# A change to a kernel

A Trainium2 kernel in raw Bass. Each change is traced through the code before it is run; then its result is given, and at the end why.

## The inputs

From the reference program:

~~~python
kernel_name = 'mk_conv_attn_hybrid_d2_conv_nhwc512_r2_f02397'
~~~

The reference program's inputs, by name, type and shape:

~~~text
x: float32 [8, 56, 56, 256]
L0_conv_W_u: float32 [512, 256]
L0_conv_b_u: float32 [512]
L0_conv_W_v: float32 [512, 256]
L0_conv_b_v: float32 [512]
L0_conv_W_o: float32 [256, 512]
L0_conv_b_o: float32 [256]
L0_conv_rpe_in_w: float32 [256, 2]
L0_conv_rpe_in_b: float32 [256]
L0_conv_rpe_h_w: float32 [3, 256, 256]
L0_conv_rpe_h_b: float32 [3, 256]
L0_conv_rpe_out_w: float32 [512, 256]
L0_conv_rpe_out_b: float32 [512]
L1_attn_W_qkv: float32 [768, 256]
L1_attn_W_proj: float32 [256, 256]
L1_attn_b_proj: float32 [256]
L1_ffn_fc1_w: float32 [1024, 256]
L1_ffn_fc1_b: float32 [1024]
L1_ffn_fc2_w: float32 [128, 1024]
L1_ffn_fc2_b: float32 [128]
~~~

## The kernel

This version passes the check below. Parts that the changes do not touch are left out, as marked.

~~~python
from contextlib import ExitStack
import numpy as np
import concourse.bass as bass
from concourse import mybir
F32 = mybir.dt.float32
ACT = mybir.ActivationFunctionType
ALU = mybir.AluOpType
AX = mybir.AxisListType
BATCH, SIDE, CH = 8, 56, 256
TOKENS = SIDE * SIDE
WIDE = 512
POINTS = 2 * SIDE
# ... lines 13 to 16 left out
HALVES = CH // 128
CHUNK_ROWS = 8
CHUNK = CHUNK_ROWS * SIDE
CHUNKS = TOKENS // CHUNK
TILE = 2 * SIDE
TILES = CHUNK // TILE
# ... lines 23 to 25 left out
HEAD = 32
HIDDEN = 1024
V_SCALE = float((HEAD ** -0.5) * CH // 8)
RMS_EPS = 1e-08
GN_EPS = 1e-05
ATT_EPS = 1e-06
# ... lines 32 to 34 left out
def shape_constants():
# ... lines 36 to 46 left out
    c["col_fwd"] = np.stack([np.concatenate([np.cos(w), np.sin(w)], 0), np.concatenate([-np.sin(w), np.cos(w)], 0)], 1)
    w = angles(tap, full)
    c["col_taps"] = np.stack([np.cos(w), np.sin(w), -np.sin(w)], 1)
    w = angles(full, pos)
    c["col_inv"] = np.stack([np.concatenate([np.cos(w), np.sin(w)], 1), np.concatenate([-np.sin(w), np.cos(w)], 1)], 1) / POINTS
    w = angles(freq, pos)
    weight = np.where((freq == 0) | (freq == SIDE), 1.0, 2.0)[:, None] / POINTS
    edge = np.where((freq == 0) | (freq == SIDE), 0.0, 1.0)[:, None]
    c["row_inv"] = np.concatenate([weight * np.cos(w), -weight * edge * np.sin(w)], 0)
    c["ident"] = np.eye(128)
    c["ones"] = np.ones((128, 128))
# ... lines 58 to 63 stand in the diff
    c["pair_down"] = pair.reshape(HALVES, 128, 128).transpose(1, 0, 2)
    c["pair_up"] = pair.T
    c["pair_tok"] = np.kron(np.eye(SIDE), np.ones((2, 1)))
    at = np.linspace(0.0, 1.0, CH, dtype=np.float32) * np.float32(CH // 2 - 1)
    lo = np.clip(np.floor(at).astype(np.int32), 0, CH // 2 - 2)
    frac = at - lo.astype(np.float32)
    interp = np.zeros((CH, CH // 2), np.float32)
    interp[np.arange(CH), lo] += np.float32(1.0) - frac
    interp[np.arange(CH), lo + 1] += frac
    c["interp"] = interp.reshape(HALVES, 128, 128).transpose(1, 0, 2)
# ... lines 74 to 76 left out
class Tools:
# ... lines 78 to 86 left out
    def sb(self, name, shape):
        return self.phase.enter_context(self.nc.sbuf_tensor(f"{self.tag}_{name}", shape, F32))
    def ps(self, name, shape):
        return self.phase.enter_context(self.nc.psum_tensor(f"{self.tag}_{name}_ps", shape, F32))
    def sem(self, name):
        self.semaphores.append(self.nc.alloc_semaphore(name=f"{self.tag}_{name}"))
        return self.semaphores[-1]
def kernel_rows_phase(nc, d):
    with Tools(nc, "kr") as T:
# ... lines 96 to 114 left out
        consts_in, squared, rectified, rooted, eps_added, inverted, normed = (
            T.sem(n) for n in ("consts_in", "squared", "rectified", "rooted", "eps_added", "inverted", "normed"))
# ... lines 117 to 239 left out
def columns_phase(nc, d):
    with Tools(nc, "co") as T:
# ... lines 242 to 251 left out
        v_ps = [T.ps(f"v{i}", [128, 2 * WIDE]) for i in range(2)]
# ... lines 253 to 255 left out
        consts_in, taps_loaded, taps_mm, spec_ready, fwd_mm, multiplied, combined, inv_mm, y_ready = (T.sem(n) for n in names)
# ... lines 257 to 281 left out
                def step(k, more):
                    if more:
                        sp.wait_ge(taps_mm, k + 1)
                        load_taps(sp, k + 1)
                    for pair in range(PAIRS):
                        if more:
                            sp.wait_ge(fwd_mm, k * BATCH + 2 * pair + 2)
                            load_v(sp, k + 1, pair)
                        sp.wait_ge(y_ready, k * BATCH + 2 * pair + 2)
                        store_y(sp, k, pair)
# ... lines 292 to 346 left out
                def step(k, i, more):
                    for b in range(BATCH):
                        if b == BATCH // 2 and more:
                            spectrum(k + 1, 1 - i)
                        act.wait_ge(inv_mm, k * BATCH + b + 1)
                        if b % 2 == 0:
                            act.wait_ge(y_stored[b // 2], k * 32)
                        nc.scalar.activation(y_out[:, b, :], y_ps[b % 2][:2 * SIDE, :], ACT.Copy).then_inc(y_ready, 1)
# ... lines 355 to 361 left out
                def step(k, i):
                    dve.wait_ge(spec_ready, k + 1)
                    for b in range(BATCH):
                        dve.wait_ge(fwd_mm, k * BATCH + b + 1)
                        dve.wait_ge(combined, k * BATCH + max(b - 1, 0))
                        nc.vector.tensor_tensor(direct[b % 2][:], v_ps[b % 2][:POINTS, :], spec[i][:, :2 * WIDE], ALU.mult)
                        nc.vector.tensor_tensor(cross[b % 2][:], v_ps[b % 2][:POINTS, :], spec[i][:, WIDE:],
                                                ALU.mult).then_inc(multiplied, 1)
# ... lines 370 to 375 left out
                def step(k):
                    for b in range(BATCH):
                        pool.wait_ge(multiplied, k * BATCH + b + 1)
                        pool.wait_ge(inv_mm, k * BATCH + max(b - 1, 0))
                        nc.gpsimd.tensor_tensor(prod[b % 2][:, :WIDE], direct[b % 2][:, :WIDE], direct[b % 2][:, WIDE:], ALU.subtract)
                        nc.gpsimd.tensor_tensor(prod[b % 2][:, WIDE:], cross[b % 2][:, :WIDE], cross[b % 2][:, WIDE:],
                                                ALU.add).then_inc(combined, 1)
# ... lines 383 to 386 left out
def stats_phase(nc, d):
    with Tools(nc, "st") as T:
        ident, group_mean = T.sb("ident", [128, 128]), T.sb("group_mean", [128, 128])
# ... lines 390 to 397 left out
        consts_in, transposed, measured, chain, group_mm, rooted, row_mm, rows_made, rows_stored = (
            T.sem(n) for n in ("consts_in", "transposed", "measured", "chain", "group_mm", "rooted", "row_mm",
                               "rows_made", "rows_stored"))
        seen = T.sem("seen")
        x_loaded = [T.sem(f"x_loaded{i}") for i in range(CHUNKS)]
        LINKS = 8
        with nc.Block() as block:
# ... lines 405 to 415 left out
            def _(pe):
                pe.wait_ge(consts_in, 32)
                with pe.Fori(0, BATCH) as b:
# ... lines 419 to 432 left out
                    for i, col in enumerate((scale, shift)):
                        for h in range(HALVES):
                            at = (i * HALVES + h) * 128
# ... lines 436 to 477 left out
def project_phase(nc, d):
    with Tools(nc, "pr") as T:
        w_v = T.sb("w_v", [128, HALVES, WIDE])
        v_bias = T.sb("v_bias", [TILE, WIDE])
        ident = T.sb("ident", [128, 128])
# ... lines 483 to 494 left out
        v_ps = [T.ps(f"v{i}", [128, 512]) for i in range(2)]
# ... lines 496 to 500 left out
        loaded = [T.sem(f"loaded{u}") for u in range(2)]
# ... lines 502 to 675 left out
def mix_phase(nc, d):
    with Tools(nc, "mx") as T:
# ... lines 678 to 682 left out
        ident = T.sb("ident", [128, 128])
# ... lines 684 to 692 left out
        t1 = [T.sb(f"t1{u}", [TILE, TILES, CH]) for u in range(2)]
# ... lines 694 to 697 left out
        n1_t = [T.sb(f"n1_t{u}", [128, HALVES, CHUNK]) for u in range(2)]
        BLOCKS = WIDE // 128
# ... lines 700 to 721 left out
        with nc.Block() as block:
# ... lines 723 to 795 left out
                def step(before, now, after):
                    if after:
                        gate_mm(*after, range(0, 2))
                    if before:
                        transpose_norm(*before)
                    if after:
                        gate_mm(*after, range(2, BLOCKS))
                    output_mm(*now)
                    if after:
                        inverse_rows(*after)
# ... lines 806 to 836 left out
                def step(before, now, after):
                    if after:
                        gates(*after, range(0, 2))
                    if before:
                        take_norm(*before)
                    if after:
                        gates(*after, range(2, BLOCKS))
                    if before:
                        store_norm(*before)
                    roots(*now)
# ... lines 847 to 854 left out
            def _(dve):
                def mixes(s, u):
# ... lines 857 to 859 left out
                    for c in range(BLOCKS):
                        dve.wait_ge(y_mm, g * BLOCKS + c + 1)
                        nc.vector.tensor_tensor(mixed[u][:, c, :], gate[u][:, c, :], y_ps[c][:, :CHUNK],
                                                ALU.mult).then_inc(mixed_ready, 1)
                def take_norm(s, u):
# ... lines 865 to 867 left out
                    nc.vector.tensor_copy(n1_t[u][:, 1, :], o_ps[1][:, :CHUNK]).then_inc(nt1_ready, 1)
                def residual_norm(s, u):
# ... lines 870 to 872 left out
                    for pair in range(TILES // 2):
                        dve.wait_ge(o_mm, 2 * g + pair + 1)
                        nc.vector.tensor_tensor(t1[u][:, 2 * pair:2 * pair + 2, :],
                                                o_ps[pair][:TILE, :].rearrange("p (t c) -> p t c", t=2),
                                                resid[u][:, 2 * pair:2 * pair + 2, :], ALU.add).then_inc(t1_ready, 1)
# ... lines 878 to 887 left out
                    nc.vector.tensor_scalar(var[u][:], moments[u][:, :, 1], LN_EPS, None, ALU.add).then_inc(var_ready, 1)
                def normalise(s, u):
                    g = 2 * s + u
                    dve.wait_ge(rooted, g + 1)
                    nc.vector.reciprocal(inv[u][:], root[u][:]).then_inc(inverted, 1)
                    dve.wait_ge(inverted, g + 1)
                    nc.vector.scalar_tensor_tensor(out=shift[u][:], in0=moments[u][:, :, 0], scalar=-1.0, in1=inv[u][:],
                                                   op0=ALU.mult, op1=ALU.mult).then_inc(shift_ready, 1)
# ... lines 896 to 901 left out
                def step(before, now, after):
                    if before:
                        take_norm(*before)
                    residual_norm(*now)
                    if after:
                        mixes(*after)
                    normalise(*now)
                mixes(0, 0)
                all_steps(dve, step)
                take_norm(PAIRS - 1, 1)
def attention_phase(nc, d):
    with Tools(nc, "at") as T:
# ... lines 914 to 982 stand in the diff
                        pool.wait_ge(t1_loaded[j % 2], (b * PER_SLOT[j % 2] + j // 2 + 1) * 16)
                        nc.gpsimd.tensor_tensor(t1[j % 2][:], t1[j % 2][:], p_bias[:].unsqueeze(1).to_broadcast([TILE, TILES, CH]),
                                                ALU.add).then_inc(t1_biased, 1)
            @block.tensor
# ... lines 987 to 1207 stand in the diff
        PAIRS_T = CHUNK // 2
        fc1_raw = T.sb("fc1_raw", [128, HALVES, HIDDEN])
        interp = T.sb("interp", [128, HALVES, 128])
        fc1 = T.sb("fc1", [128, HIDDEN])
        fc1_bias = T.sb("fc1_bias", [128, NB])
        fc2 = T.sb("fc2", [128, NB, 128])
        fc2_bias = T.sb("fc2_bias", [128, 1])
        pair_tok = T.sb("pair_tok", [TILE, SIDE])
        pair_down = T.sb("pair_down", [128, HALVES, 128])
        pair_up = T.sb("pair_up", [128, CH])
        t2 = [T.sb(f"t2{u}", [TILE, TILES, CH]) for u in range(2)]
# ... lines 1219 to 1232 left out
        (consts_in, fc1_mm, fc1_ready, measured, aggregated, var_ready, rooted, inverted, shift_ready, n2_ready, base_ready,
         pairs_mm, pairs_ready, low_mm, low_ready, hid_mm, hid_ready, new_mm, change_ready, up_mm, out_ready) = (
            T.sem(n) for n in ("consts_in", "fc1_mm", "fc1_ready", "measured", "aggregated", "var_ready", "rooted", "inverted",
                               "shift_ready", "n2_ready", "base_ready", "pairs_mm", "pairs_ready", "low_mm", "low_ready",
                               "hid_mm", "hid_ready", "new_mm", "change_ready", "up_mm", "out_ready"))
        loaded, stored = ([T.sem(f"{n}{u}") for u in range(2)] for n in ("loaded", "stored"))
        seen = T.sem("seen")
# ... lines 1240 to 1249 left out
        with nc.Block() as block:
            @block.sync
            def _(sp):
                for tile, name in loads:
                    sp.dma_start(tile[:], d[name]).then_inc(consts_in, 16)
# ... lines 1255 to 1258 left out
                        sp.dma_start(t2[u][:], d["t2_tiles"][s * 2 + u]).then_inc(loaded[u], 16)
# ... lines 1260 to 1420 left out
def program(nc, d):
    def scratch(name, shape):
# ... lines 1423 to 1431 left out
    scratch("t2_tiles", (chunks, TILE, TILES, CH))
# ... lines 1433 to 1468 left out
~~~

## The check

Each version is built for the chip and then run in the instruction-level simulator with its race detector on. The run must end, and the outputs must be finite and agree with the reference within bounds. A version can fail by a data race, a semaphore race, a deadlock, NaN or inf, wrong values, a read of memory that it has not written, or a refusal by the build. The simulator fills memory that was never written with NaN and refuses most reads of bytes that still belong to an earlier tile. The race detector takes semaphore waits and drains, with what follows from them, as order. Queue order serves between TensorE's matmuls and transposes, except in the row-tile case below; on another engine it does not order a compute instruction's write after an earlier compute instruction's read, whatever the distance. It also counts as data races, when nothing orders them, two engines on one PSUM bank and 32-partition quadrant, reads included; two matmuls from different row tiles of one tiling mode into one bank and quadrant; and two Pool instructions in which different Q7 cores both read or both write the same 16 partitions, the cores being counted from each operand's start partition. A wait on an engine's compute instruction covers its earlier compute instructions. Most reads of SBUF or PSUM bytes last written under another tensor's name are refused, padding included.

## Change 1, to the kernel above

~~~diff
--- before.py
+++ after.py
@@ -58,6 +58,12 @@
     c["mean_ch"] = np.full((128, 128), 1.0 / CH)
     c["group_mean"] = np.kron(np.eye(16), np.full((8, 8), 1.0 / 8))
     c["same_head"] = np.kron(np.eye(128 // HEAD), np.ones((HEAD, HEAD)))
+    heads = np.kron(np.eye(128 // HEAD), np.ones((1, HEAD)))
+    blocks = np.stack([np.kron(np.eye(4)[x][:, None], heads) for x in range(4)], 0)
+    c["row_head"] = np.tile(blocks, (1, CHUNKS, 1)).transpose(2, 0, 1)
+    spread = np.stack([np.kron(np.eye(CHUNKS)[j][:, None], blocks[x]) for j in range(CHUNKS) for x in range(4)], 1)
+    c["spread"] = spread
+    c["z_rows"] = spread.reshape(-1, CHUNKS, 4, 128).sum(1)[:, 2:]
     p, q = np.meshgrid(np.arange(TAPS_PAD) - (SIDE - 1), tap, indexing="ij")
     c["coords"] = np.stack([p.ravel(), q.ravel()], 0)
     pair = np.kron(np.eye(CH // 2), np.ones((2, 1))) * 0.5
@@ -914,69 +920,83 @@
         NT = CHUNKS * TILES
         HB = 128 // HEAD
         BLOCKS = 4
+        SETS = BLOCKS * HB
+        COMPACT = CHUNKS * SETS
+        AHEAD = COMPACT - SETS
+        STRIDE = 2 * COMPACT - SETS
         w_qkv = T.sb("w_qkv", [128, HALVES, 3 * CH])
         w_proj = T.sb("w_proj", [128, HALVES, CH])
         p_bias = T.sb("p_bias", [TILE, CH])
         ident = T.sb("ident", [128, 128])
         same_head = T.sb("same_head", [128, 128])
-        ones = T.sb("ones", [128, 128])
+        row_head = T.sb("row_head", [128, BLOCKS, COMPACT])
+        spread = T.sb("spread", [COMPACT, CHUNKS * BLOCKS, 128])
+        z_rows = T.sb("z_rows", [COMPACT, HALVES, 128])
         n_t = [T.sb(f"n_t{i}", [128, HALVES, CHUNK]) for i in range(2)]
-        qk = T.sb("qk", [TILE, NT, 2 * CH])
+        qk_t = T.sb("qk_t", [128, BLOCKS, TOKENS])
+        k = T.sb("k", [TILE, NT, CH])
         v = T.sb("v", [TILE, NT, CH])
-        qk_t = T.sb("qk_t", [128, BLOCKS, TOKENS])
-        part = T.sb("part", [128, BLOCKS, CHUNKS])
+        part, part2 = (T.sb(n, [128, BLOCKS, CHUNKS]) for n in ("part", "part2"))
         total, total_eps, total2, total2_eps = (T.sb(n, [128, BLOCKS]) for n in ("total", "total_eps", "total2", "total2_eps"))
-        sel, sel2, weighted = (T.sb(n, [128, BLOCKS, HB]) for n in ("sel", "sel2", "weighted"))
-        const, const2 = T.sb("const", [TILE, BLOCKS * HB]), T.sb("const2", [TILE, BLOCKS * HB])
-        flow = T.sb("flow", [TILE, NT, BLOCKS * HB])
-        inv_flow = T.sb("inv_flow", [TILE, NT, BLOCKS * HB])
-        kept = T.sb("kept", [TILE, NT, BLOCKS * HB])
-        clipped, source = T.sb("clipped", [TILE, NT, 2 * HB]), T.sb("source", [TILE, NT, 2 * HB])
-        alloc, factor = T.sb("alloc", [TILE, NT, 2 * HB]), T.sb("factor", [TILE, NT, 2 * HB])
-        z, z_inv = T.sb("z", [128, 2 * HB]), T.sb("z_inv", [128, 2 * HB])
-        kv_scale, kv = T.sb("kv_scale", [128, HALVES, 128]), T.sb("kv", [128, HALVES, 128])
-        upd = [T.sb(f"upd{i}", [TILE, CH]) for i in range(2)]
-        upd_t = [T.sb(f"upd_t{i}", [128, HALVES, TILE]) for i in range(2)]
+        sel = T.sb("sel", [128, AHEAD + BLOCKS * (STRIDE + HB)])
+        const, const2 = T.sb("const", [COMPACT, 1]), T.sb("const2", [COMPACT, 1])
+        flow, inv_flow, kept, clipped, alloc, factor, source = (T.sb(n, [COMPACT, CHUNK]) for n in (
+            "flow", "inv_flow", "kept", "clipped", "alloc", "factor", "source"))
+        source_tok = T.sb("source_tok", [TILE, TILES, COMPACT])
+        scratch = T.sb("scratch", [128, CHUNK])
+        z_part, z_inv, z_factor = T.sb("z_part", [COMPACT, 1]), T.sb("z_inv", [128, HALVES]), T.sb("z_factor", [128, HALVES])
+        kv = T.sb("kv", [128, HALVES, 128])
+        fb = [T.sb(f"fb{i}", [128, CHUNK]) for i in range(2)]
+        upd_t = [T.sb(f"upd_t{i}", [128, HALVES, CHUNK]) for i in range(2)]
         t1 = [T.sb(f"t1{i}", [TILE, TILES, CH]) for i in range(2)]
         t2 = [T.sb(f"t2{i}", [TILE, TILES, CH]) for i in range(2)]
         bank = [T.ps(f"bank{i}", [128, 512]) for i in range(8)]
-        qk_ps, v_ps, turn_ps = bank[0:2], bank[2:4], bank[4:8]
-        flow_ps, const_ps, sums_ps, kept_ps, const2_ps, z_ps = bank[0], bank[1], bank[2], bank[3], bank[4], bank[5]
-        kv_ps = bank[6:8]
-        upd_ps, updt_ps, proj_ps = bank[0:2], bank[2:4], bank[4:6]
-        (consts_in, qk_mm, v_mm, qk_ready, v_ready, turned, odd_out, even_out, summed, link, flow_mm, sums_mm, kept_mm, z_mm,
-         alloc_ready, source_ready, v_scaled, kv_mm, upd_mm, upd_ready, updt_mm, updt_ready, proj_mm, t1_biased, t2_ready) = (
-            T.sem(n) for n in (
-                "consts_in", "qk_mm", "v_mm", "qk_ready", "v_ready", "turned", "odd_out", "even_out", "summed", "link", "flow_mm",
-                "sums_mm", "kept_mm", "z_mm", "alloc_ready", "source_ready", "v_scaled", "kv_mm", "upd_mm", "upd_ready", "updt_mm",
-                "updt_ready", "proj_mm", "t1_biased", "t2_ready"))
+        qt_ps, flow_ps, kept_ps, sum_ps, kt_ps = bank[0:2], bank[2], bank[3], bank[4:6], bank[6:8]
+        turn_ps, z_ps, kv_ps = bank[0], bank[1], bank[2:4]
+        fb_ps, upd_ps, proj_ps = bank[0:2], bank[4:6], bank[6:8]
+        CONST = CHUNK
+        (consts_in, cleared, qt_mm, qt_ready, kt_mm, k_ready, v_ready, const_mm, flow_mm, spread_mm, sum_ready, kept_mm, link,
+         alloc_ready, source_ready, turn_mm, turned, z_mm, v_scaled, kv_mm, fb_mm, fb_ready, upd_mm, upd_ready, proj_mm,
+         t1_biased, t2_ready) = (T.sem(n) for n in (
+             "consts_in", "cleared", "qt_mm", "qt_ready", "kt_mm", "k_ready", "v_ready", "const_mm", "flow_mm", "spread_mm",
+             "sum_ready", "kept_mm", "link", "alloc_ready", "source_ready", "turn_mm", "turned", "z_mm", "v_scaled", "kv_mm",
+             "fb_mm", "fb_ready", "upd_mm", "upd_ready", "proj_mm", "t1_biased", "t2_ready"))
         n_loaded, t1_loaded, t2_stored = ([T.sem(f"{n}{i}") for i in range(2)] for n in ("n_loaded", "t1_loaded", "t2_stored"))
+        QT, UPDS, SUMS = CHUNKS * BLOCKS, CHUNKS * HALVES, CHUNKS * TILES // 2
         PER_SLOT = [(CHUNKS + 1) // 2, CHUNKS // 2]
-        LINKS = 18
         ALL_LINKS = {name: i + 1 for i, name in enumerate((
-            "total", "total_eps", "sel", "const", "flow", "inv_flow", "weighted", "total2", "total2_eps", "sel2", "const2",
-            "kept", "clipped", "factor", "z", "z_inv", "kv_scale", "kv"))}
+            "total", "total_eps", "sel", "const", "flow", "inv_flow", "total2", "total2_eps", "sel2", "const2",
+            "kept", "clipped", "factor", "z_inv", "z_factor", "kv"))}
+        LINKS = len(ALL_LINKS)
         loads = [(w_qkv, "w_qkv"), (w_proj, "w_proj"), (p_bias, "p_bias"), (ident, "ident"), (same_head, "same_head"),
-                 (ones, "ones")]
+                 (row_head, "row_head"), (spread, "spread"), (z_rows, "z_rows")]
         head_mask = same_head[:, 0:128:HEAD]
         def wait_link(eng, b, name):
             eng.wait_ge(link, b * LINKS + ALL_LINKS[name])
-        def slot_free(b, j, per=1):
-            return (b * CHUNKS + max(j - 1, 0)) * per
+        def window(x, j):
+            at = AHEAD + x * STRIDE - j * SETS
+            return sel[:, at:at + COMPACT]
+        sel_heads = sel[:, AHEAD:].rearrange("p (x w) -> p x w", x=BLOCKS)[:, :, :HB]
         with nc.Block() as block:
             @block.sync
             def _(sp):
                 for tile, name in loads:
                     sp.dma_start(tile[:], d[name]).then_inc(consts_in, 16)
                 with sp.Fori(0, BATCH) as b:
+                    for i in range(2 * CHUNKS):
+                        if i < 2:
+                            sp.wait_ge(kt_mm, b * NT)
+                        elif i < CHUNKS + 2:
+                            sp.wait_ge(qt_mm, b * QT + (i - 1) * BLOCKS)
+                        else:
+                            sp.wait_ge(kt_mm, b * NT + (i - CHUNKS - 1) * TILES)
+                        sp.dma_start(n_t[i % 2][:], d["n1_t"][b * CHUNKS + i % CHUNKS]).then_inc(n_loaded[i % 2], 16)
                     for j in range(CHUNKS):
-                        sp.wait_ge(v_mm, slot_free(b, j, TILES))
-                        sp.dma_start(n_t[j % 2][:], d["n1_t"][b * CHUNKS + j]).then_inc(n_loaded[j % 2], 16)
-                    for j in range(CHUNKS):
-                        sp.wait_ge(t2_ready, slot_free(b, j, TILES))
+                        sp.wait_ge(t2_ready, b * SUMS + max(j - 1, 0) * TILES // 2)
                         sp.dma_start(t1[j % 2][:], d["t1_tiles"][b * CHUNKS + j]).then_inc(t1_loaded[j % 2], 16)
             @block.gpsimd
             def _(pool):
+                nc.gpsimd.memset(sel[:], 0.0).then_inc(cleared, 1)
                 pool.wait_ge(consts_in, 16 * len(loads))
                 with pool.Fori(0, BATCH) as b:
                     for j in range(CHUNKS):
@@ -987,221 +1007,260 @@
             def _(pe):
                 pe.wait_ge(consts_in, 16 * len(loads))
                 with pe.Fori(0, BATCH) as b:
-                    def turn(j):
-                        pe.wait_ge(qk_ready, (b * CHUNKS + j + 1) * TILES)
-                        pe.wait_ge(odd_out, (b * CHUNKS + j) * 2)
-                        pe.wait_ge(even_out, (b * CHUNKS + j) * 2)
-                        if j == 0:
-                            pe.wait_ge(t2_ready, b * NT)
+                    def loaded(i):
+                        pe.wait_ge(n_loaded[i % 2], (b * CHUNKS + i // 2 + 1) * 16)
+                    def project_t(j):
+                        loaded(j)
                         for x in range(BLOCKS):
-                            for t in range(TILES):
-                                last = nc.tensor.transpose(turn_ps[x][:, t * TILE:(t + 1) * TILE],
-                                                           qk[:, j * TILES + t, x * 128:(x + 1) * 128], ident[:TILE, :TILE])
-                            last.then_inc(turned, 1)
-                    pe.wait_ge(upd_ready, b * NT)
-                    pe.wait_ge(updt_ready, b * NT)
-                    for j in range(CHUNKS):
-                        pe.wait_ge(n_loaded[j % 2], (b * PER_SLOT[j % 2] + j // 2 + 1) * 16)
-                        for t in range(TILES):
-                            n = j * TILES + t
-                            lhs = [n_t[j % 2][:, h, t * TILE:(t + 1) * TILE] for h in range(HALVES)]
-                            pe.wait_ge(qk_ready, b * NT + max(n - 1, 0))
+                            n = BLOCKS * j + x
+                            if n >= 2:
+                                pe.wait_ge(qt_ready, b * QT + n - 1)
+                            else:
+                                pe.wait_ge(qt_ready, b * QT)
+                                pe.wait_ge(fb_ready, b * UPDS)
                             for h in range(HALVES):
-                                last = nc.tensor.matmul(qk_ps[n % 2][:TILE, :], lhs[h], w_qkv[:, h, :2 * CH],
-                                                        start=h == 0, stop=h == HALVES - 1)
-                            last.then_inc(qk_mm, 1)
+                                last = nc.tensor.matmul(qt_ps[n % 2][:, :CHUNK], w_qkv[:, h, x * 128:(x + 1) * 128],
+                                                        n_t[j % 2][:, h, :], start=h == 0, stop=h == HALVES - 1)
+                            last.then_inc(qt_mm, 1)
+                    def project(j):
+                        i = CHUNKS + j
+                        loaded(i)
+                        for n in range(j * TILES, (j + 1) * TILES):
+                            t = n % TILES
+                            pe.wait_ge(k_ready, b * NT + max(n - 1, 0))
                             pe.wait_ge(v_ready, b * NT + max(n - 1, 0))
                             for h in range(HALVES):
-                                last = nc.tensor.matmul(v_ps[n % 2][:TILE, :CH], lhs[h], w_qkv[:, h, 2 * CH:],
-                                                        start=h == 0, stop=h == HALVES - 1)
-                            last.then_inc(v_mm, 1)
-                            if t == 0 and j:
-                                turn(j - 1)
-                    turn(CHUNKS - 1)
-                    def head_sums(selection, const_bank, out_bank, done):
+                                last = nc.tensor.matmul(kt_ps[n % 2][:TILE, :], n_t[i % 2][:, h, t * TILE:(t + 1) * TILE],
+                                                        w_qkv[:, h, CH:], start=h == 0, stop=h == HALVES - 1)
+                            last.then_inc(kt_mm, 1)
+                    def head_sums(sums, out_bank, done):
                         for x in range(BLOCKS):
-                            nc.tensor.matmul(const_bank[:TILE, x * HB:(x + 1) * HB], ones[:, :TILE],
-                                             selection[:, (x + 2) % BLOCKS, :], start=True, stop=True)
-                        for t in range(NT):
+                            y = (x + 2) % BLOCKS
+                            last = nc.tensor.matmul(out_bank[:COMPACT, CONST:CONST + 1], row_head[:, x, :], sums[:, y:y + 1],
+                                                    start=x == 0, stop=x == BLOCKS - 1)
+                        last.then_inc(const_mm, 1)
+                        for j in range(CHUNKS):
                             for x in range(BLOCKS):
-                                last = nc.tensor.matmul(out_bank[:TILE, (t * BLOCKS + x) * HB:(t * BLOCKS + x + 1) * HB],
-                                                        qk_t[:, x, t * TILE:(t + 1) * TILE], selection[:, (x + 2) % BLOCKS, :],
-                                                        start=True, stop=True)
+                                last = nc.tensor.matmul(out_bank[:COMPACT, :CHUNK], window(x, j),
+                                                        qk_t[:, x, j * CHUNK:(j + 1) * CHUNK],
+                                                        start=j == 0 and x == 0, stop=j == CHUNKS - 1 and x == BLOCKS - 1)
                         last.then_inc(done, 1)
+                    for j in range(CHUNKS):
+                        project_t(j)
+                    pe.wait_ge(t2_ready, b * SUMS)
+                    project(0)
+                    project(1)
                     wait_link(pe, b, "sel")
-                    pe.wait_ge(qk_ready, (b + 1) * NT)
+                    head_sums(total_eps, flow_ps, flow_mm)
+                    project(2)
+                    wait_link(pe, b, "inv_flow")
+                    for n in range(QT):
+                        pe.wait_ge(sum_ready, b * QT + max(n - 1, 0))
+                        nc.tensor.matmul(sum_ps[n % 2][:, :CHUNK], spread[:, n, :], inv_flow[:],
+                                         start=True, stop=True).then_inc(spread_mm, 1)
+                    project(3)
+                    wait_link(pe, b, "sel2")
+                    head_sums(total2_eps, kept_ps, kept_mm)
+                    project(4)
+                    project(5)
+                    pe.wait_ge(source_ready, b + 1)
+                    for t in range(TILES):
+                        last = nc.tensor.transpose(turn_ps[:TILE, t * COMPACT:(t + 1) * COMPACT],
+                                                   source[:, t * TILE:(t + 1) * TILE], ident[:COMPACT, :COMPACT])
+                    last.then_inc(turn_mm, 1)
+                    for h in range(HALVES):
+                        last = nc.tensor.matmul(z_ps[:, h:h + 1], z_rows[:, h, :], z_part[:], start=True, stop=True)
+                    last.then_inc(z_mm, 1)
+                    project(6)
+                    for h in range(HALVES):
+                        for n in range(NT):
+                            if h == 0 and n % TILES == 0:
+                                pe.wait_ge(v_scaled, b * CHUNKS + n // TILES + 1)
+                            last = nc.tensor.matmul(kv_ps[h][:, :128], k[:, n, h * 128:(h + 1) * 128],
+                                                    v[:, n, h * 128:(h + 1) * 128], start=n == 0, stop=n == NT - 1)
+                        last.then_inc(kv_mm, 1)
+                    def update(j):
+                        for h in range(HALVES):
+                            n = HALVES * j + h
+                            if n >= 2:
+                                pe.wait_ge(fb_ready, b * UPDS + n - 1)
+                            nc.tensor.matmul(fb_ps[n % 2][:, :CHUNK], spread[:, BLOCKS * j + h, :], factor[:],
+                                             start=True, stop=True).then_inc(fb_mm, 1)
+                        for h in range(HALVES):
+                            n = HALVES * j + h
+                            if n == 0:
+                                wait_link(pe, b, "kv")
+                            if n >= 2:
+                                pe.wait_ge(upd_ready, b * UPDS + n - 1)
+                            nc.tensor.matmul(upd_ps[n % 2][:, :CHUNK], kv[:, h, :], qk_t[:, h, j * CHUNK:(j + 1) * CHUNK],
+                                             start=True, stop=True).then_inc(upd_mm, 1)
+                    def output(j):
+                        pe.wait_ge(upd_ready, b * UPDS + HALVES * (j + 1))
+                        for pair in range(TILES // 2):
+                            n = j * TILES // 2 + pair
+                            if n >= 2:
+                                pe.wait_ge(t2_ready, b * SUMS + n - 1)
+                            for t in (2 * pair, 2 * pair + 1):
+                                for h in range(HALVES):
+                                    last = nc.tensor.matmul(proj_ps[n % 2][:TILE, (t % 2) * CH:(t % 2 + 1) * CH],
+                                                            upd_t[j % 2][:, h, t * TILE:(t + 1) * TILE], w_proj[:, h, :],
+                                                            start=h == 0, stop=h == HALVES - 1)
+                            last.then_inc(proj_mm, 1)
+                    wait_link(pe, b, "factor")
+                    pe.wait_ge(turned, b + 1)
+                    wait_link(pe, b, "z_inv")
                     pe.wait_ge(v_ready, (b + 1) * NT)
-                    head_sums(sel, const_ps, flow_ps, flow_mm)
-                    wait_link(pe, b, "inv_flow")
-                    for x in range(BLOCKS):
-                        for t in range(NT):
-                            last = nc.tensor.matmul(sums_ps[:, x * HB:(x + 1) * HB], qk[:, t, x * 128:(x + 1) * 128],
-                                                    inv_flow[:, t, x * HB:(x + 1) * HB], start=t == 0, stop=t == NT - 1)
-                    last.then_inc(sums_mm, 1)
-                    wait_link(pe, b, "sel2")
-                    head_sums(sel2, const2_ps, kept_ps, kept_mm)
-                    pe.wait_ge(source_ready, b + 1)
-                    nc.tensor.matmul(z_ps[:, :NT * 2 * HB], ones[:TILE, :], source[:].rearrange("p t h -> p (t h)"),
-                                     start=True, stop=True).then_inc(z_mm, 1)
+                    pe.wait_ge(k_ready, (b + 1) * NT)
                     for j in range(CHUNKS):
-                        pe.wait_ge(v_scaled, b * CHUNKS + j + 1)
-                        for t in range(j * TILES, (j + 1) * TILES):
-                            for h in range(HALVES):
-                                last = nc.tensor.matmul(kv_ps[h][:, :128], qk[:, t, (2 + h) * 128:(3 + h) * 128],
-                                                        v[:, t, h * 128:(h + 1) * 128], start=t == 0, stop=t == NT - 1)
-                    last.then_inc(kv_mm, 1)
-                    wait_link(pe, b, "kv")
-                    for n in range(NT + 2):
-                        if n < NT:
-                            pe.wait_ge(upd_ready, b * NT + max(n - 1, 0))
-                            for h in range(HALVES):
-                                last = nc.tensor.matmul(upd_ps[n % 2][:TILE, h * 128:(h + 1) * 128],
-                                                        qk_t[:, h, n * TILE:(n + 1) * TILE], kv[:, h, :], start=True, stop=True)
-                            last.then_inc(upd_mm, 1)
-                        if 1 <= n <= NT:
-                            pe.wait_ge(upd_ready, b * NT + n)
-                            pe.wait_ge(updt_ready, b * NT + max(n - 2, 0))
-                            for h in range(HALVES):
-                                last = nc.tensor.transpose(updt_ps[(n - 1) % 2][:, h * TILE:(h + 1) * TILE],
-                                                           upd[(n - 1) % 2][:, h * 128:(h + 1) * 128], ident[:TILE, :TILE])
-                            last.then_inc(updt_mm, 1)
-                        if n >= 2:
-                            pe.wait_ge(updt_ready, b * NT + n - 1)
-                            pe.wait_ge(t2_ready, b * NT + max(n - 3, 0))
-                            for h in range(HALVES):
-                                last = nc.tensor.matmul(proj_ps[n % 2][:TILE, :CH], upd_t[n % 2][:, h, :], w_proj[:, h, :],
-                                                        start=h == 0, stop=h == HALVES - 1)
-                            last.then_inc(proj_mm, 1)
+                        update(j)
+                        if j:
+                            output(j - 1)
+                    output(CHUNKS - 1)
             @block.scalar
             def _(act):
                 with act.Fori(0, BATCH) as b:
-                    def take_odd(j):
-                        for i, x in enumerate((1, 3)):
-                            act.wait_ge(turned, (b * CHUNKS + j) * BLOCKS + x + 1)
-                            nc.scalar.activation(qk_t[:, x, j * CHUNK:(j + 1) * CHUNK], turn_ps[x][:, :CHUNK], ACT.Copy,
-                                                 accum_out=part[:, x, j:j + 1]).then_inc(odd_out, 1)
-                    act.wait_ge(kv_mm, b)
-                    act.wait_ge(upd_mm, b * NT)
-                    for n in range(NT):
-                        j, t = divmod(n, TILES)
-                        act.wait_ge(qk_mm, b * NT + n + 1)
-                        nc.scalar.activation(qk[:, n, :], qk_ps[n % 2][:TILE, :], ACT.Sigmoid).then_inc(qk_ready, 1)
-                        if t == 0 and j:
-                            take_odd(j - 1)
-                    take_odd(CHUNKS - 1)
+                    def take_k(j):
+                        for n in range(j * TILES, (j + 1) * TILES):
+                            act.wait_ge(kt_mm, b * NT + n + 1)
+                            nc.scalar.activation(k[:, n, :], kt_ps[n % 2][:TILE, :CH], ACT.Sigmoid).then_inc(k_ready, 1)
+                    act.wait_ge(upd_mm, b * UPDS)
+                    act.wait_ge(kv_mm, b * HALVES)
+                    for n in range(QT):
+                        j, x = divmod(n, BLOCKS)
+                        act.wait_ge(qt_mm, b * QT + n + 1)
+                        nc.scalar.activation(qk_t[:, x, j * CHUNK:(j + 1) * CHUNK], qt_ps[n % 2][:, :CHUNK], ACT.Sigmoid,
+                                             accum_out=part[:, x, j:j + 1]).then_inc(qt_ready, 1)
+                    for j in range(4):
+                        take_k(j)
                     wait_link(act, b, "kept")
-                    nc.scalar.activation(alloc[:], kept[:, :, :2 * HB], ACT.Sigmoid).then_inc(alloc_ready, 1)
+                    nc.scalar.activation(alloc[:], kept[:], ACT.Sigmoid).then_inc(alloc_ready, 1)
                     wait_link(act, b, "clipped")
-                    nc.scalar.activation(source[:], clipped[:], ACT.Exp).then_inc(source_ready, 1)
-                    for n in range(NT):
-                        j = n // TILES
-                        act.wait_ge(updt_mm, b * NT + n + 1)
-                        act.wait_ge(proj_mm, b * NT + max(n - 1, 0))
-                        nc.scalar.activation(upd_t[n % 2][:], updt_ps[n % 2][:, :2 * TILE].rearrange("p (h t) -> p h t", h=2),
-                                             ACT.Copy).then_inc(updt_ready, 1)
-                        if n % TILES == 1 and j:
-                            act.wait_ge(t2_ready, b * NT + j * TILES)
-                            act.dma_start(d["t2_tiles"][b * CHUNKS + j - 1], t2[(j - 1) % 2][:]).then_inc(t2_stored[(j - 1) % 2], 16)
-                    act.wait_ge(t2_ready, (b + 1) * NT)
-                    act.dma_start(d["t2_tiles"][b * CHUNKS + CHUNKS - 1], t2[(CHUNKS - 1) % 2][:]
-                                  ).then_inc(t2_stored[(CHUNKS - 1) % 2], 16)
+                    nc.scalar.activation(source[:], clipped[:], ACT.Exp, accum_out=z_part[:]).then_inc(source_ready, 1)
+                    take_k(4)
+                    take_k(5)
+                    act.wait_ge(turn_mm, b + 1)
+                    nc.scalar.activation(source_tok[:].rearrange("p t r -> p (t r)"), turn_ps[:TILE, :TILES * COMPACT], ACT.Copy
+                                         ).then_inc(turned, 1)
+                    take_k(6)
+                    for n in range(UPDS):
+                        j = n // HALVES
+                        act.wait_ge(fb_mm, b * UPDS + n + 1)
+                        act.wait_ge(upd_ready, b * UPDS + max(n - 1, 0))
+                        nc.scalar.activation(fb[n % 2][:], fb_ps[n % 2][:, :CHUNK], ACT.Copy).then_inc(fb_ready, 1)
+                        if n % HALVES == 1 and j >= 2:
+                            act.wait_ge(t2_ready, b * SUMS + (j - 1) * TILES // 2)
+                            act.dma_start(d["t2_tiles"][b * CHUNKS + j - 2], t2[j % 2][:]).then_inc(t2_stored[j % 2], 16)
+                    for j in range(CHUNKS - 2, CHUNKS):
+                        act.wait_ge(t2_ready, b * SUMS + (j + 1) * TILES // 2)
+                        act.dma_start(d["t2_tiles"][b * CHUNKS + j], t2[j % 2][:]).then_inc(t2_stored[j % 2], 16)
                 for i in range(2):
                     act.wait_ge(t2_stored[i], 16 * BATCH * PER_SLOT[i])
             @block.vector
             def _(dve):
                 dve.wait_ge(consts_in, 16 * len(loads))
+                dve.wait_ge(cleared, 1)
                 with dve.Fori(0, BATCH) as b:
-                    def take_even(j):
-                        for i, x in enumerate((0, 2)):
-                            dve.wait_ge(turned, (b * CHUNKS + j) * BLOCKS + x + 1)
-                            nc.vector.reduce_sum(part[:, x, j:j + 1], turn_ps[x][:, :CHUNK], axis=AX.X).then_inc(summed, 1)
-                            nc.vector.tensor_copy(qk_t[:, x, j * CHUNK:(j + 1) * CHUNK], turn_ps[x][:, :CHUNK]).then_inc(even_out, 1)
+                    def take_v(j):
+                        for n in range(j * TILES, (j + 1) * TILES):
+                            dve.wait_ge(kt_mm, b * NT + n + 1)
+                            dve.wait_ge(k_ready, b * NT + n + 1)
+                            nc.vector.tensor_copy(v[:, n, :], kt_ps[n % 2][:TILE, CH:]).then_inc(v_ready, 1)
                     def step(name, instruction):
                         instruction.then_inc(link, 1)
-                    for n in range(NT):
-                        j, t = divmod(n, TILES)
-                        dve.wait_ge(v_mm, b * NT + n + 1)
-                        nc.vector.tensor_copy(v[:, n, :], v_ps[n % 2][:TILE, :CH]).then_inc(v_ready, 1)
-                        if t == 0 and j:
-                            take_even(j - 1)
-                    take_even(CHUNKS - 1)
-                    mask3 = head_mask.unsqueeze(1).to_broadcast([128, BLOCKS, HB])
-                    def per_block(x):
-                        return x[:].unsqueeze(2).to_broadcast([128, BLOCKS, HB])
-                    def per_token(x):
-                        return x[:].unsqueeze(1).to_broadcast([TILE, NT, BLOCKS * HB])
-                    dve.wait_ge(summed, (b + 1) * CHUNKS * 2)
-                    dve.wait_ge(odd_out, (b + 1) * CHUNKS * 2)
+                    mask3 = head_mask.unsqueeze(1).to_broadcast([128, 2, HB])
+                    def select(name, sums):
+                        for x in (0, 2):
+                            y = (x + 2) % BLOCKS
+                            last = nc.vector.tensor_tensor(sel_heads[:, x:x + 2, :], mask3,
+                                                           sums[:, y:y + 2].unsqueeze(2).to_broadcast([128, 2, HB]), ALU.mult)
+                        step(name, last)
+                    dve.wait_ge(qt_ready, (b + 1) * QT)
                     step("total", nc.vector.reduce_sum(total[:], part[:], axis=AX.X))
                     wait_link(dve, b, "total")
                     step("total_eps", nc.vector.tensor_scalar(total_eps[:], total[:], ATT_EPS, None, ALU.add))
                     wait_link(dve, b, "total_eps")
-                    step("sel", nc.vector.tensor_tensor(sel[:], mask3, per_block(total_eps), ALU.mult))
+                    select("sel", total_eps)
+                    take_v(0)
+                    take_v(1)
+                    dve.wait_ge(const_mm, 2 * b + 1)
                     dve.wait_ge(flow_mm, b + 1)
-                    step("const", nc.vector.tensor_scalar(const[:], const_ps[:TILE, :BLOCKS * HB], ATT_EPS, ATT_EPS, ALU.mult, ALU.add))
+                    step("const", nc.vector.tensor_scalar(const[:], flow_ps[:COMPACT, CONST:CONST + 1], ATT_EPS, ATT_EPS,
+                                                          ALU.mult, ALU.add))
                     wait_link(dve, b, "const")
-                    step("flow", nc.vector.tensor_tensor(flow[:], flow_ps[:TILE, :NT * BLOCKS * HB].rearrange(
-                        "p (t x) -> p t x", t=NT), per_token(const), ALU.add))
+                    step("flow", nc.vector.tensor_scalar(flow[:], flow_ps[:COMPACT, :CHUNK], const[:, 0:1], None, ALU.add))
                     wait_link(dve, b, "flow")
                     step("inv_flow", nc.vector.reciprocal(inv_flow[:], flow[:]))
-                    dve.wait_ge(sums_mm, b + 1)
-                    step("weighted", nc.vector.tensor_tensor(weighted[:], sums_ps[:, :BLOCKS * HB].rearrange(
-                        "p (x h) -> p x h", x=BLOCKS), mask3, ALU.mult))
-                    wait_link(dve, b, "weighted")
-                    step("total2", nc.vector.reduce_sum(total2[:], weighted[:], axis=AX.X))
+                    take_v(2)
+                    for n in range(QT):
+                        j, x = divmod(n, BLOCKS)
+                        dve.wait_ge(spread_mm, b * QT + n + 1)
+                        dve.wait_ge(sum_ready, b * QT + n)
+                        nc.vector.scalar_tensor_tensor(out=scratch[:], in0=sum_ps[n % 2][:, :CHUNK], scalar=1.0,
+                                                       in1=qk_t[:, x, j * CHUNK:(j + 1) * CHUNK], op0=ALU.mult, op1=ALU.mult,
+                                                       accum_out=part2[:, x, j:j + 1]).then_inc(sum_ready, 1)
+                    dve.wait_ge(sum_ready, (b + 1) * QT)
+                    step("total2", nc.vector.reduce_sum(total2[:], part2[:], axis=AX.X))
                     wait_link(dve, b, "total2")
                     step("total2_eps", nc.vector.tensor_scalar(total2_eps[:], total2[:], ATT_EPS, None, ALU.add))
                     wait_link(dve, b, "total2_eps")
-                    step("sel2", nc.vector.tensor_tensor(sel2[:], mask3, per_block(total2_eps), ALU.mult))
+                    select("sel2", total2_eps)
+                    take_v(3)
+                    dve.wait_ge(const_mm, 2 * b + 2)
                     dve.wait_ge(kept_mm, b + 1)
-                    step("const2", nc.vector.tensor_scalar(const2[:], const2_ps[:TILE, :BLOCKS * HB], ATT_EPS, ATT_EPS,
+                    step("const2", nc.vector.tensor_scalar(const2[:], kept_ps[:COMPACT, CONST:CONST + 1], ATT_EPS, ATT_EPS,
                                                            ALU.mult, ALU.add))
                     wait_link(dve, b, "const2")
-                    step("kept", nc.vector.tensor_tensor(kept[:], kept_ps[:TILE, :NT * BLOCKS * HB].rearrange(
-                        "p (t x) -> p t x", t=NT), per_token(const2), ALU.add))
+                    step("kept", nc.vector.tensor_scalar(kept[:], kept_ps[:COMPACT, :CHUNK], const2[:, 0:1], None, ALU.add))
                     wait_link(dve, b, "kept")
-                    step("clipped", nc.vector.tensor_scalar(clipped[:], kept[:, :, 2 * HB:], 1.0, -1.0, ALU.min, ALU.max))
+                    step("clipped", nc.vector.tensor_scalar(clipped[:], kept[:], 1.0, -1.0, ALU.min, ALU.max))
+                    take_v(4)
+                    take_v(5)
                     dve.wait_ge(alloc_ready, b + 1)
-                    step("factor", nc.vector.tensor_tensor(factor[:], inv_flow[:, :, :2 * HB], alloc[:], ALU.mult))
-                    dve.wait_ge(source_ready, b + 1)
+                    step("factor", nc.vector.tensor_tensor(factor[:], inv_flow[:], alloc[:], ALU.mult))
+                    def scale_v(j):
+                        dve.wait_ge(v_ready, b * NT + (j + 1) * TILES)
+                        for t in range(TILES):
+                            heads = v[:, j * TILES + t, :].rearrange("p (h c) -> p h c", c=HEAD)
+                            each = source_tok[:, t, j * SETS + 2 * HB:(j + 1) * SETS].unsqueeze(2).to_broadcast([TILE, 2 * HB, HEAD])
+                            last = nc.vector.tensor_tensor(heads, heads, each, ALU.mult)
+                        last.then_inc(v_scaled, 1)
+                    dve.wait_ge(turned, b + 1)
+                    take_v(6)
                     for j in range(CHUNKS):
-                        tiles = slice(j * TILES, (j + 1) * TILES)
-                        heads = v[:, tiles, :].rearrange("p t (h c) -> p (t h) c", c=HEAD)
-                        each = source[:, tiles, :].rearrange("p t h -> p (t h)").unsqueeze(2).to_broadcast([TILE, TILES * 2 * HB, HEAD])
-                        nc.vector.tensor_tensor(heads, heads, each, ALU.mult).then_inc(v_scaled, 1)
+                        scale_v(j)
                     dve.wait_ge(z_mm, b + 1)
-                    step("z", nc.vector.reduce_sum(z[:], z_ps[:, :NT * 2 * HB].rearrange("p (t h) -> p h t", t=NT), axis=AX.X))
-                    wait_link(dve, b, "z")
-                    step("z_inv", nc.vector.reciprocal(z_inv[:], z[:]))
+                    step("z_inv", nc.vector.reciprocal(z_inv[:], z_ps[:, :HALVES]))
                     wait_link(dve, b, "z_inv")
+                    step("z_factor", nc.vector.tensor_scalar(z_factor[:], z_inv[:], TOKENS / V_SCALE, None, ALU.mult))
+                    wait_link(dve, b, "z_factor")
                     for h in range(HALVES):
-                        last = nc.vector.scalar_tensor_tensor(
-                            out=kv_scale[:, h, :].rearrange("p (a c) -> p a c", c=HEAD),
-                            in0=z_inv[:, h * HB:(h + 1) * HB].unsqueeze(2).to_broadcast([128, HB, HEAD]), scalar=TOKENS / V_SCALE,
-                            in1=same_head[:].rearrange("p (a c) -> p a c", c=HEAD), op0=ALU.mult, op1=ALU.mult)
-                    step("kv_scale", last)
-                    wait_link(dve, b, "kv_scale")
-                    dve.wait_ge(kv_mm, b + 1)
-                    for h in range(HALVES):
-                        last = nc.vector.tensor_tensor(kv[:, h, :], kv_ps[h][:, :128], kv_scale[:, h, :], ALU.mult)
+                        dve.wait_ge(kv_mm, b * HALVES + h + 1)
+                        last = nc.vector.scalar_tensor_tensor(out=kv[:, h, :], in0=kv_ps[h][:, :128], scalar=z_factor[:, h:h + 1],
+                                                              in1=same_head[:], op0=ALU.mult, op1=ALU.mult)
                     step("kv", last)
-                    for n in range(NT + 2):
-                        if n < NT:
-                            dve.wait_ge(upd_mm, b * NT + n + 1)
-                            dve.wait_ge(updt_mm, b * NT + max(n - 1, 0))
-                            nc.vector.tensor_tensor(upd[n % 2][:].rearrange("p (h c) -> p h c", c=HEAD),
-                                                    upd_ps[n % 2][:TILE, :CH].rearrange("p (h c) -> p h c", c=HEAD),
-                                                    factor[:, n, :].unsqueeze(2).to_broadcast([TILE, 2 * HB, HEAD]),
-                                                    ALU.mult).then_inc(upd_ready, 1)
-                        if n >= 2:
-                            m = n - 2
-                            j, t = divmod(m, TILES)
-                            if t == 0:
-                                dve.wait_ge(t1_biased, b * CHUNKS + j + 1)
-                                dve.wait_ge(t2_stored[j % 2], (b * PER_SLOT[j % 2] + j // 2) * 16)
-                            dve.wait_ge(proj_mm, b * NT + m + 1)
-                            nc.vector.tensor_tensor(t2[j % 2][:, t, :], proj_ps[m % 2][:TILE, :CH], t1[j % 2][:, t, :],
-                                                    ALU.add).then_inc(t2_ready, 1)
+                    def take_update(j):
+                        for h in range(HALVES):
+                            n = HALVES * j + h
+                            dve.wait_ge(upd_mm, b * UPDS + n + 1)
+                            dve.wait_ge(fb_ready, b * UPDS + n + 1)
+                            if j >= 2:
+                                dve.wait_ge(proj_mm, b * SUMS + (j - 1) * TILES // 2)
+                            nc.vector.tensor_tensor(upd_t[j % 2][:, h, :], upd_ps[n % 2][:, :CHUNK], fb[n % 2][:], ALU.mult
+                                                    ).then_inc(upd_ready, 1)
+                    def add_residual(j):
+                        dve.wait_ge(t1_biased, b * CHUNKS + j + 1)
+                        dve.wait_ge(t2_stored[j % 2], (b * PER_SLOT[j % 2] + j // 2) * 16)
+                        for pair in range(TILES // 2):
+                            n = j * TILES // 2 + pair
+                            dve.wait_ge(proj_mm, b * SUMS + n + 1)
+                            nc.vector.tensor_tensor(t2[j % 2][:, 2 * pair:2 * pair + 2, :],
+                                                    proj_ps[n % 2][:TILE, :].rearrange("p (t c) -> p t c", t=2),
+                                                    t1[j % 2][:, 2 * pair:2 * pair + 2, :], ALU.add).then_inc(t2_ready, 1)
+                    for j in range(CHUNKS):
+                        take_update(j)
+                        if j:
+                            add_residual(j - 1)
+                    add_residual(CHUNKS - 1)
 def ffn_phase(nc, d):
     with Tools(nc, "ff") as T:
         NB = HIDDEN // 128
~~~

### Trace

1. Hunks in order.
   - Constants: adds `row_head`, `spread`, `z_rows`.
   - Tiles: `qk` becomes `k`; flow data becomes row-compact `[COMPACT, CHUNK]`; `sel` becomes one padded strip; `source_tok`, `fb` and others are new. The eight PSUM banks get new roles.
   - Semaphores and `ALL_LINKS` are renamed (16 links).
   - SP loads `n_t` twice per batch and counts `t2_ready` in pairs. Pool gets a memset of `sel`.
   - PE, ACT and DVE programs are rewritten.

2. Sizes: CHUNK=448, CHUNKS=7, TILES=4, NT=28, HB=4, SETS=16, COMPACT=112, AHEAD=96, STRIDE=208, QT=28, UPDS=14, SUMS=14. Large SBUF items per partition: `qk_t` 50176, `k` and `v` 28672 each, `spread` 14336, seven flow tiles 12544, `t1` and `t2` 16384, `n_t` 7168, `upd_t` 7168, `w_qkv` 6144. With the rest the total is about 190.5 thousand bytes, 186 KiB. The Trainium skill's SBUF page gives about 208 KiB usable, so it fits. PSUM has eight 2 KiB tiles, which is exactly eight banks.

3. Constants. `heads` is (4,128), `blocks` is (4,16,128), tiled to (4,112,128) and transposed to (128,4,112), matching `row_head`. `spread` stacks (112,128) over j then x into (112,28,128), index 4j+x. `z_rows` reshapes to (112,7,4,128), sums over j and keeps x=2,3, giving (112,2,128). All match the tiles. How `d` registers them is left out.

4. Does `window` pick the right columns, given that `sel_heads` uses width 212 and `window` uses 208? Block x sits at 96+212x. Window (x,j) starts at 96+208x-16j, so the block lands at offset 16j+4x. Neighbours lie 212 columns away, outside 112. Extremes: x=0,j=6 starts at 0; x=3,j=0 ends at 832, below 944. The two widths are intended, and row = 16j+4x+head. Unwritten columns are zero from `memset(sel[:], 0.0)`. DVE waits `cleared` before its first write, and PE waits link `sel`, so both are ordered after it.

5. Flow bank. `head_sums` first accumulates column 448 over x, then columns 0..447 with a second start. That start clears bits but not data (the Trainium skill's PSUM page), and the constant group has already ended, so the constant survives. DVE reads only after `flow_mm`, when PE has left bank 2. The constant sums `total_eps[y]` over each head, equal to the old ones-matmul over `sel`. PE reads `total_eps` after link 3, which lies past link 2.

6. Math of the rest. `spread[:, 4j+x, :]` broadcasts row (j,x,head) of `inv_flow` to 128 channels; times `qk_t`, accumulated into `part2[:, x, j]`, it gives the old masked `weighted` sum. `z_part` rows summed by `z_rows` give the exp totals of heads x=2,3. `kv` is scaled by row, where the old code scaled by column head; under `same_head` both are the same head. `source_tok[:, t, 16j+8:16j+16]` holds rows x=2,3 of chunk j, eight heads. `upd` comes out already transposed as [channel, token], so `output` contracts over channels correctly. Values agree.

7. `n_t` slots. i=2 waits `qt_mm` 4 (chunk 0 read); i=8 waits 28, covering chunk 6 in slot 0; i=9 waits `kt_mm` 4, covering project(0), which used i=7 in slot 1; i=13 waits 20, covering project(4) with i=11. Next batch i=0,1 wait all 28. `loaded(i)` expects `b*7 + i//2 + 1` increments of 16, seven loads per slot. No two loads of one semaphore overlap.

8. Banks.
   - 0,1: qt, then turn/z, then fb. `qt_ready` is complete before link `sel`; `turned` and link `z_inv` are waited before fb. The next batch waits `fb_ready` b*14.
   - 2,3: kv over flow/kept. Links `inv_flow` and, through `source_ready`, `kept` close the reads. The next flow follows link `kv`.
   - 4,5: sum then upd. `sel2` follows all `sum_ready`; `output(6)` waits all `upd_ready`.
   - 6,7: kt then proj. PE waits `t2_ready` b*14 before project(0), and `v_ready`, `k_ready` (b+1)*28 before update.

9. Can ACT and DVE meet on a kt bank? DVE waits `k_ready` n+1, after ACT's read of tile n. ACT's n+2 needs PE's n+2, which waits `v_ready` n+1. No collision.

10. Deadlock on the front half. PE project(0),(1) needs `take_v(0)`,`(1)`, which DVE runs after `sel` and before `const_mm`. Project(2) pairs with `take_v(2)` after `inv_flow`. Project(3) at n=14 needs `v_ready` 13, from `take_v(3)` after `sel2`, which needs only spread results. ACT runs `take_k(0..3)`, then `kept`. Projects 4,5 precede PE's `source_ready` wait; n=18 needs v 17, which needs `take_k(4)` after the exp, which needs only `clipped`, already past `kept_mm`. Project(6) follows turn and z; ACT runs `take_k(6)` after `turned`, and DVE `take_v(6)` likewise. No cycle.

11. Deadlock on the back half. PE runs update(0), update(1), output(0), update(2). ACT at n=5 writes fb first, then waits `t2_ready` 2, from `add_residual(0)`, which follows `take_update(1)` and needs `proj_mm` 1 and 2. DVE `take_update(2)` needs `fb_ready` up to 6 and `proj_mm` 2, both met. `add_residual(2)` needs store 0, issued by ACT at n=5. Last trip: n=13 waits 10, from adds 0..4; `add_residual(6)` needs stores 0,2,4, and store 4 is issued there. The final stores wait 12 and 14.

12. Same-engine hazards. `scratch` is rewritten each n, but DVE waits `sum_ready` b*28+n first. `fb[n%2]` waits `upd_ready` n-1, so n-2 is consumed. `upd_t` waits `proj_mm` for j>=2; for j<2 the previous batch's adds waited for every proj. `z_part` is rewritten after ACT waited `fb_mm`, which lies after z on PE. `qk_t` waits `upd_mm` b*14, and `k` waits `kv_mm` b*2; the increment sits inside `for h`, two per batch. `clipped` is rewritten after DVE saw `turned`. The link names follow DVE order 1..16, and later link waits cover the earlier reads. Ordered.

13. Operand legality. Each VectorE instruction has at most one PSUM tensor. Matmul N is at most 512, K is 112 or 128, and start partitions are 0. Pool touches only SBUF. `scalar_tensor_tensor` with `accum_out` is new in these lines; the Trainium skill describes an accumulator output for VectorE without naming this op, so a small build risk remains.

14. Weighing: no fault was found. The riskiest new access is `sel` read through shifted windows and rewritten between passes; `dve.wait_ge(flow_mm, b + 1)` and `dve.wait_ge(kept_mm, b + 1)` close it. The residue is the accumulator form and the unseen constant registration. The forecast is a pass.

Verdict before the run: it passes the check (chance of passing: 86 in 100).

### Result

The version passed the check.

## Why change 1 passed

A near version failed with a data race:

~~~text
PsumBankConflict: PSUM bank conflict (core 0): Activation READ(at_bank6_ps) and the earlier DVE READ(at_bank6_ps) both use PSUM bank 6, partitions 0-31, and nothing orders them: the earlier instruction is DVE instruction #3853 and engine Activation is only synchronized with DVE instructions through #3848.
Prior Instruction I-5029 : DVE TensorCopy wait:S[at_kt_mm]>=R[DVE_tmp_5026] out=[dt.float32@at_v_set:[[7168, 112], [1, 256]]] in=[dt.float32@at_bank6_ps_set+256:[[512, 112], [1, 256]]]  update:S[at_v_ready]++1
[cut]
~~~

From that version to this one:

~~~diff
--- before.py
+++ after.py
@@ -1164,4 +1164,5 @@
                         for n in range(j * TILES, (j + 1) * TILES):
                             dve.wait_ge(kt_mm, b * NT + n + 1)
+                            dve.wait_ge(k_ready, b * NT + n + 1)
                             nc.vector.tensor_copy(v[:, n, :], kt_ps[n % 2][:TILE, CH:]).then_inc(v_ready, 1)
                     def step(name, instruction):
~~~

The tightest place is the `kt_ps` bank pair, 6 and 7. Each bank holds one tile's k half (columns 0 to 255) and v half (from `CH`), and two engines read it: ACT with `kt_ps[n % 2][:TILE, :CH]` and DVE with `kt_ps[n % 2][:TILE, CH:]`. Both become ready on the same `kt_mm` count, so without more they can read one bank and quadrant together. The check counts that as a race, reads included, and the Trainium skill's PSUM page says two engines reading one bank and quadrant raise `PSUM_COLLISION`, even at disjoint columns.

`dve.wait_ge(k_ready, b * NT + n + 1)` holds DVE until ACT has read tile n. In the other direction, PE's `pe.wait_ge(v_ready, b * NT + max(n - 1, 0))` keeps tile n from being written before DVE has read tile n-2, and ACT waits on that tile's `kt_mm`.

The near version lacks only the DVE line. Its message names that pair: an Activation read of `at_bank6_ps` against DVE's TensorCopy, whose input starts at +256, updating `at_v_ready` and waiting only on `at_kt_mm`. Columns differ; the bank does not. The kernel before the change gave the two engines separate banks, `qk_ps` and `v_ps`.

On a chip. No chip run of this version is shown, and a pass in the simulator leaves that open.

The trace in hindsight. Step 9 decided it: `k_ready` n+1 puts DVE's read after ACT's, and `v_ready` n+1 holds PE's tile n+2, for which ACT waits.

Step 14 ranks the `sel` windows as the riskiest access; the near version broke on the kt bank instead.

Step 11 recounts: "PE runs update(0), update(1), output(0), update(2)" is the opening order of the loop, and `add_residual(0)` does need `proj_mm` 1 and 2.

Step 4 recounts: x=3, j=0 ends at 96+624+112=832, below 96+848=944.

The pass settles, for build and simulator, step 13's doubt about `accum_out` on `scalar_tensor_tensor` and step 3's left-out registration of constants. Step 2's space total recounts too: the printed SBUF tiles, small ones included, sum to 190,460 bytes per partition.

To carry over. When a change packs two results into one PSUM bank and leaves two engines to evacuate them, check for a wait between the two reads as well as between each read and the next matmul; disjoint columns do not separate them.
